# Exchange of the first and second layer-norm applications between the Vector and Pool engines, with the FFN down-projection moved to the other PSUM bank and the transpose of `x2_tm` moved ahead of `q2` in the step

A Trainium2 kernel in raw Bass, reviewed for correctness before it was run.

## The reference

~~~python
import numpy as np
import jax
import jax.numpy as jnp
def _softmax(x, axis=-1):
    return jax.nn.softmax(x, axis=axis)
def _gelu(x):
    return jax.nn.gelu(x, approximate=True)
def _silu(x):
    return jax.nn.silu(x)
def _sigmoid(x):
    return jax.nn.sigmoid(x)
def _layernorm(x, axis=-1, eps=1e-05):
    m = jnp.mean(x, axis=axis, keepdims=True)
    v = jnp.var(x, axis=axis, keepdims=True)
    return (x - m) / jnp.sqrt(v + eps)
def _scatter_add(tgt, idx, src, axis=0):
    return tgt.at[idx].add(src)
def _segment_sum(src, seg, n):
    return jax.ops.segment_sum(src, seg, n)
kernel_name = 'mk_decoder_postln_d1_seqx_r4_f02ba1'
def setup_inputs(seed: int=0):
    np.random.seed(seed)
    _w = jnp.asarray
    def _rec_inputs():
        import jax
        import jax.numpy as jnp
        _rk = jax.random.key(seed)
        x = 7.22e-05 + 1 * jax.random.normal(jax.random.fold_in(_rk, 1), (16, 256, 256), jnp.float32)
        _lenS = 256 - jax.random.randint(jax.random.fold_in(_rk, 7), (16,), 0, max(1, 256 // 4) + 1, jnp.int32)
        _lenS2 = 256 - jax.random.randint(jax.random.fold_in(_rk, 8), (16,), 0, max(1, 256 // 4) + 1, jnp.int32)
        _ctx_1024P = jax.random.normal(jax.random.fold_in(_rk, 11), (16, 16, 256), jnp.float32)
        _ctx_1024c = jax.random.dirichlet(jax.random.fold_in(_rk, 511), 0.3 * jnp.ones((16,), jnp.float32), (16, 256))
        _ctx_1024t = jnp.einsum('bsk,bkd->bsd', _ctx_1024c, _ctx_1024P)
        _ctx_1024t = _ctx_1024t * jax.lax.rsqrt(jnp.mean(jnp.square(_ctx_1024t)) + 1e-12) * 0.953939
        ctx_1024 = 4.13588e-05 + 0.999923 * (_ctx_1024t + 0.3 * jax.random.normal(jax.random.fold_in(_rk, 611), (16, 256, 256), jnp.float32))
        itok_BxSx2_0_63 = jax.random.randint(jax.random.fold_in(_rk, 12), (16, 256, 2), 0, 64, jnp.int32)
        return (x, ctx_1024, itok_BxSx2_0_63)
    x, ctx_1024, itok_BxSx2_0_63 = _rec_inputs()
    def _L0_attn_setup():
        import jax, jax.numpy as jnp
        import numpy as np
        NUM_HEADS = 32
        EPS = 1e-15
        key = jax.random.key(seed)
        k1, k2, k3, k4 = jax.random.split(key, 4)
        B, N, C = (8, 1024, 256)
        x = jax.random.normal(k1, (B, N, C), dtype=jnp.float32)
        qkv_weight = jax.random.normal(k2, (3 * C, C), dtype=jnp.float32) * C ** (-0.5)
        proj_weight = jax.random.normal(k3, (C, C), dtype=jnp.float32) * C ** (-0.5)
        proj_bias = jax.random.normal(k4, (C,), dtype=jnp.float32) * 0.01
        return {'x': x, 'qkv_weight': qkv_weight, 'proj_weight': proj_weight, 'proj_bias': proj_bias}
    _L0_attn_all = _L0_attn_setup()
    _L0_attn_in = {k: v for k, v in _L0_attn_all.items() if k in ('qkv_weight', 'proj_weight', 'proj_bias')}
    del _L0_attn_all
    def _L0_xattn_setup():
        import jax, jax.numpy as jnp
        import numpy as np
        ROPE_BASE = 100.0
        def _rope1d(tok, pos):
            D = tok.shape[-1]
            inv_freq = 1.0 / ROPE_BASE ** (jnp.arange(0, D, 2, dtype=jnp.float32) / D)
            ang = pos[..., None].astype(jnp.float32) * inv_freq
            cos = jnp.concatenate([jnp.cos(ang), jnp.cos(ang)], -1)[:, None]
            sin = jnp.concatenate([jnp.sin(ang), jnp.sin(ang)], -1)[:, None]
            x1, x2 = jnp.split(tok, 2, axis=-1)
            rot = jnp.concatenate([-x2, x1], -1)
            return tok * cos.astype(tok.dtype) + rot * sin.astype(tok.dtype)
        def _rope2d(tok, pos):
            t_y, t_x = jnp.split(tok, 2, axis=-1)
            return jnp.concatenate([_rope1d(t_y, pos[..., 0]), _rope1d(t_x, pos[..., 1])], -1)
        key0 = jax.random.key(seed)
        ks = jax.random.split(key0, 10)
        B, Nq, Nk, C, H = (4, 512, 512, 256, 16)
        s = 1.0 / np.sqrt(C)
        return {'query': jax.random.normal(ks[0], (B, Nq, C), jnp.float32), 'key': jax.random.normal(ks[1], (B, Nk, C), jnp.float32), 'value': jax.random.normal(ks[2], (B, Nk, C), jnp.float32), 'qpos': jax.random.randint(ks[3], (B, Nq, 2), 0, 64), 'kpos': jax.random.randint(ks[4], (B, Nk, 2), 0, 64), 'Wq': jax.random.normal(ks[5], (C, C), jnp.float32) * s, 'Wk': jax.random.normal(ks[6], (C, C), jnp.float32) * s, 'Wv': jax.random.normal(ks[7], (C, C), jnp.float32) * s, 'Wo': jax.random.normal(ks[8], (C, C), jnp.float32) * s, 'bo': jax.random.normal(ks[9], (C,), jnp.float32) * 0.01}
    _L0_xattn_all = _L0_xattn_setup()
    _L0_xattn_in = {k: v for k, v in _L0_xattn_all.items() if k in ('Wq', 'Wk', 'Wv', 'Wo', 'bo')}
    del _L0_xattn_all
    def _L0_ffn_setup():
        import jax, jax.numpy as jnp
        import numpy as np
        D_MODEL, D_FF, RANK = (256, 1024, 64)
        B, S = (4, 1024)
        key = jax.random.key(seed)
        ks = jax.random.split(key, 7)
        return {'x': jax.random.normal(ks[0], (B, S, D_MODEL), dtype=jnp.float32), 'U1': jax.random.normal(ks[1], (D_MODEL, RANK), dtype=jnp.float32) * 0.02, 'V1': jax.random.normal(ks[2], (RANK, D_FF), dtype=jnp.float32) * 0.02, 'b1': jnp.zeros((D_FF,), dtype=jnp.float32), 'U2': jax.random.normal(ks[3], (D_FF, RANK), dtype=jnp.float32) * 0.02, 'V2': jax.random.normal(ks[4], (RANK, D_MODEL), dtype=jnp.float32) * 0.02, 'b2': jnp.zeros((D_MODEL,), dtype=jnp.float32)}
    _L0_ffn_all = _L0_ffn_setup()
    _L0_ffn_in = {k: v for k, v in _L0_ffn_all.items() if k in ('U1', 'V1', 'b1', 'U2', 'V2', 'b2')}
    del _L0_ffn_all
    return {'x': x, 'ctx_1024': ctx_1024, 'itok_BxSx2_0_63': itok_BxSx2_0_63, 'L0_attn_qkv_weight': _L0_attn_in['qkv_weight'], 'L0_attn_proj_weight': _L0_attn_in['proj_weight'], 'L0_attn_proj_bias': _L0_attn_in['proj_bias'], 'L0_xattn_Wq': _L0_xattn_in['Wq'], 'L0_xattn_Wk': _L0_xattn_in['Wk'], 'L0_xattn_Wv': _L0_xattn_in['Wv'], 'L0_xattn_Wo': _L0_xattn_in['Wo'], 'L0_xattn_bo': _L0_xattn_in['bo'], 'L0_ffn_U1': _L0_ffn_in['U1'], 'L0_ffn_V1': _L0_ffn_in['V1'], 'L0_ffn_b1': _L0_ffn_in['b1'], 'L0_ffn_U2': _L0_ffn_in['U2'], 'L0_ffn_V2': _L0_ffn_in['V2'], 'L0_ffn_b2': _L0_ffn_in['b2']}
def reference(x, ctx_1024, itok_BxSx2_0_63, L0_attn_qkv_weight, L0_attn_proj_weight, L0_attn_proj_bias, L0_xattn_Wq, L0_xattn_Wk, L0_xattn_Wv, L0_xattn_Wo, L0_xattn_bo, L0_ffn_U1, L0_ffn_V1, L0_ffn_b1, L0_ffn_U2, L0_ffn_V2, L0_ffn_b2):
    import jax
    import jax.numpy as jnp
    def _L0_attn_ref(x, qkv_weight, proj_weight, proj_bias):
        import jax, jax.numpy as jnp
        import numpy as np
        NUM_HEADS = 32
        EPS = 1e-15
        B, N, C = x.shape
        H = NUM_HEADS
        D = C // H
        qkv = jax.nn.relu(jnp.einsum('bnc,oc->bno', x, qkv_weight))
        qkv = qkv.reshape(B, N, 3, H, D)
        q, k, v = (qkv[:, :, 0], qkv[:, :, 1], qkv[:, :, 2])
        v_pad = jnp.concatenate([v, jnp.ones((B, N, H, 1), dtype=v.dtype)], axis=-1)
        vk = jnp.einsum('bnhe,bnhd->bhed', v_pad.astype(jnp.float32), k.astype(jnp.float32))
        vk_q = jnp.einsum('bhed,bnhd->bnhe', vk, q.astype(jnp.float32))
        proj_input = (vk_q[..., :D] / (vk_q[..., D:] + EPS)).astype(qkv.dtype)
        proj_input = proj_input.reshape(B, N, C)
        y = jnp.einsum('bnc,oc->bno', proj_input, proj_weight) + proj_bias
        return y
    def _L0_xattn_ref(query, key, value, qpos, kpos, Wq, Wk, Wv, Wo, bo):
        import jax, jax.numpy as jnp
        import numpy as np
        ROPE_BASE = 100.0
        def _rope1d(tok, pos):
            D = tok.shape[-1]
            inv_freq = 1.0 / ROPE_BASE ** (jnp.arange(0, D, 2, dtype=jnp.float32) / D)
            ang = pos[..., None].astype(jnp.float32) * inv_freq
            cos = jnp.concatenate([jnp.cos(ang), jnp.cos(ang)], -1)[:, None]
            sin = jnp.concatenate([jnp.sin(ang), jnp.sin(ang)], -1)[:, None]
            x1, x2 = jnp.split(tok, 2, axis=-1)
            rot = jnp.concatenate([-x2, x1], -1)
            return tok * cos.astype(tok.dtype) + rot * sin.astype(tok.dtype)
        def _rope2d(tok, pos):
            t_y, t_x = jnp.split(tok, 2, axis=-1)
            return jnp.concatenate([_rope1d(t_y, pos[..., 0]), _rope1d(t_x, pos[..., 1])], -1)
        B, Nq, C = query.shape
        H = 16
        D = C // H
        scale = D ** (-0.5)
        q = (query @ Wq.T).reshape(B, Nq, H, D).transpose(0, 2, 1, 3)
        k = (key @ Wk.T).reshape(B, key.shape[1], H, D).transpose(0, 2, 1, 3)
        v = (value @ Wv.T).reshape(B, value.shape[1], H, D).transpose(0, 2, 1, 3)
        q = _rope2d(q.astype(jnp.float16), qpos).astype(jnp.float32)
        k = _rope2d(k.astype(jnp.float16), kpos).astype(jnp.float32)
        scores = jnp.einsum('bhqd,bhkd->bhqk', q, k) * scale
        attn = jax.nn.softmax(scores, axis=-1)
        x = jnp.einsum('bhqk,bhkd->bhqd', attn, v)
        x = x.transpose(0, 2, 1, 3).reshape(B, Nq, C)
        return x @ Wo.T + bo
    def _L0_ffn_ref(x, U1, V1, b1, U2, V2, b2):
        import jax, jax.numpy as jnp
        import numpy as np
        D_MODEL, D_FF, RANK = (256, 1024, 64)
        B, S = (4, 1024)
        P = jnp.einsum('bsd,dr->bsr', x, U1)
        H = jax.nn.gelu(jnp.einsum('bsr,rf->bsf', P, V1) + b1)
        Q = jnp.einsum('bsf,fr->bsr', H, U2)
        return jnp.einsum('bsr,rd->bsd', Q, V2) + b2
    x = _layernorm(x + _L0_attn_ref(x, L0_attn_qkv_weight, L0_attn_proj_weight, L0_attn_proj_bias), axis=-1)
    x = _layernorm(x + _L0_xattn_ref(x, ctx_1024, ctx_1024, itok_BxSx2_0_63, itok_BxSx2_0_63, L0_xattn_Wq, L0_xattn_Wk, L0_xattn_Wv, L0_xattn_Wo, L0_xattn_bo), axis=-1)
    x = _layernorm(x + _L0_ffn_ref(x, L0_ffn_U1, L0_ffn_V1, L0_ffn_b1, L0_ffn_U2, L0_ffn_V2, L0_ffn_b2), axis=-1)
    return x
_drawn_inputs = setup_inputs
def setup_inputs(seed=0):
    import zlib
    import numpy as np
    out = dict(_drawn_inputs(seed))
    spreads = {'L0_ffn_b1': (0.0, 0.8), 'L0_ffn_b2': (0.0, 0.8)}
    factors = {'L0_attn_proj_bias': 7.435,
     'L0_xattn_bo': 6.253,
     'L0_ffn_U1': 8.0,
     'L0_ffn_V1': 8.0,
     'L0_ffn_U2': 8.0,
     'L0_ffn_V2': 8.0}
    for name, (base, spread) in spreads.items():
        noise = np.random.default_rng([zlib.crc32(name.encode()), seed]).standard_normal(out[name].shape)
        drawn = base * np.exp(spread * noise) if base else spread * noise
        out[name] = jnp.asarray(drawn.astype(out[name].dtype))
    for name, factor in factors.items():
        out[name] = (out[name] * factor).astype(out[name].dtype)
    return out
~~~

## The kernel before

This version passed the check below.

Parts that the change does not touch are left out, as marked.

~~~python
from contextlib import ExitStack
import numpy as np
import concourse.bass as bass
from concourse import mybir
F32 = mybir.dt.float32
F32R = mybir.dt.float32r
F16 = mybir.dt.float16
I32 = mybir.dt.int32
U32 = mybir.dt.uint32
ALU = mybir.AluOpType
ACT = mybir.ActivationFunctionType
AX = mybir.AxisListType
P = 128
B, T, C = 16, 256, 256
TT = T // P
CC = C // P
H1, D1 = 32, 8
G1 = P // D1
H2, D2 = 16, 16
HG = 6
NG = -(-H2 // HG)
QR = HG * D2
HEADS = [h for g in range(CC) for h in range(8 * g, 8 * g + HG)] + [h for h in range(H2) if h % 8 >= HG]
NQ = 8
HC = 4
HP = 32
VW = P + G1
R, F = 64, 1024
FB = 512
NFB = B * T // FB
NF = F // P
SCALE = float(D2) ** -0.5
LN_EPS = 1e-5
DEN_EPS = 1e-15
MAX_UNIT = 256.0
MAX_CLAMP = 1.6e7
MAGIC = 1.5 * 2.0 ** 23
TWO_PI = 2 * np.pi
PI_A = 6.28125
PI_B = float(np.float32(np.float32((TWO_PI - PI_A) * 2 ** 20).round() / 2 ** 20))
PI_C = float(np.float32(TWO_PI - PI_A - PI_B))
HALF_PI = float(np.float32(np.pi / 2))
PI_LOW = 3.1415925
def wait(eng, sem, value):
    if not isinstance(value, int) or value > 0:
        eng.wait_ge(sem, value)
def build(nc, a):
    ctx = ExitStack()
    with ctx:
        def sb(name, shape, dt=F32):
            return ctx.enter_context(nc.sbuf_tensor(name, shape, dt))
        def pb(name, shape, dt=F32):
            return ctx.enter_context(nc.psum_tensor(name, shape, dt))
        def sem(name):
            return ctx.enter_context(nc.semaphore(name))
# ... lines 56 to 97 left out
        den1 = sb("den1", [P, TT, CC, G1])
        rden1 = sb("rden1", [P, TT, CC, G1])
        lin_tm = sb("lin_tm", [P, TT, C])
        lin_fm = sb("lin_fm", [P, CC, T])
        xb_tm = sb("xb_tm", [P, TT, C])
        y1 = sb("y1", [P, TT, C])
        st1 = sb("st1", [P, TT, 6])
        mv1 = sb("mv1", [P, TT, 2])
        ve1 = sb("ve1", [P, TT])
        nm1 = sb("nm1", [P, TT])
        rs1 = sb("rs1", [P, TT])
        x1_tm = sb("x1_tm", [P, TT, C])
        x1b = sb("x1b", [P, 2, TT, C])
        x1_fm = parts("x1_fm", [P, CC, T])
        k16 = sb("k16", [P, CC, T], F16)
        q16 = sb("q16", [P, CC, T], F16)
        rot, k_rot = sb("rot", [P, CC, T], F16), sb("k_rot", [P, CC, T], F16)
        q_cos, k_cos = sb("q_cos", [P, CC, T], F16), sb("k_cos", [P, CC, T], F16)
        q_sin, k_sin = sb("q_sin", [P, CC, T], F16), sb("k_sin", [P, CC, T], F16)
# ... lines 117 to 147 left out
        SC = [pb(f"SC{i}", [P, HC, T]) for i in range(2)]
        FR = [pb(f"FR{i}", [P, 512]) for i in range(2)]
        BK = [pb(f"BK{i}", [P, 512]) for i in range(2)]
# ... lines 151 to 195 left out
        def wait_apart(eng, sem, value):
            wait(eng, sem, value)
            eng.sem_inc(s_apart, 1)
        N_W_REST = 9
        N_ONES, N_ZEROS = 3, 7
        N_K_DMA = H2
        LAST = B - 1
# ... lines 203 to 209 left out
        N_STAGED = [16, 16, 16, 16, 32, 32]
        N_MAIN = 4
        block = ctx.enter_context(nc.Block())
        @block.sync
        def _(sp):
            def load_x(m, par):
                wait(sp, s_xs, m - 1)
                sp.dma_start(x_fm[:, par], a["x_fm"][bass.ds(m, 1)].rearrange("o p c t -> (o p) c t")
                             ).then_inc(s_x_fm[par], 16)
                wait(sp, s_cs, m - 1)
                sp.dma_start(c_fm[:, par], a["c_fm"][bass.ds(m, 1)].rearrange("o p c t -> (o p) c t")
                             ).then_inc(s_c_fm[par], 16)
                wait(sp, s_xb, m - 1)
                sp.dma_start(x_tm[:, par], a["x_tm"][bass.ds(m, 1)].rearrange("o p c t -> (o p) c t")
                             ).then_inc(s_x_tm[par], 16)
            def place_k(n, par):
                wait_apart(sp, s_k_rope, n + 1)
                wait(sp, s_s2_mm, NQ * (n - 1))
                for i, h in enumerate(HEADS):
                    src, dst = D2 * (h % 8), D2 * (i % HG)
# ... lines 230 to 265 left out
            def keep(p, par):
                sp.wait_ge(s_x2b, p + 2)
                sp.dma_start(a["x2"][bass.ds(p, 1)].rearrange("o p t c -> (o p) t c"), x2b[:, par]
                             ).then_inc(s_x2_out, 16)
                wait_apart(sp, s_x2_out, 16 * (p + 1))
            def step(b, par, ahead=True, tail=True):
                if ahead:
                    load_x(b + 2, par)
# ... lines 274 to 305 left out
        def _(pool):
            def split_in(m, h, par, src, dst, loaded, used, s_hi, s_lo):
                wait(pool, loaded[par], 16 * (h + 1))
                wait_apart(pool, *used)
                hi, lo, x = flat(dst[0][:]), flat(dst[1][:]), flat(src[:, par])
                pool.tensor_scalar(hi, x, 1.0, 0.0, ALU.mult, ALU.add).then_inc(s_hi, 1)
                pool.wait_ge(s_hi, m + 1)
                pool.tensor_tensor(lo, x, hi.bitcast(F32), ALU.subtract).then_inc(s_lo, 1)
            def split_x(m, h, par):
                split_in(m, h, par, x_fm, xs_fm, s_x_fm, (s_q1_mm, m), s_x_hi, s_xs)
            def split_c(m, h, par):
                split_in(m, h, par, c_fm, cs_fm, s_c_fm, (s_v2_mm, m), s_c_hi, s_cs)
            def residual_bias(m, h, par):
                pool.wait_ge(s_x_tm[par], 16 * (h + 1))
                wait(pool, s_proj_ev, m)
                pool.tensor_tensor(xb_tm[:], x_tm[:, par], b_p1[:].unsqueeze(1).broadcast_to([P, TT, C]),
                                   ALU.add).then_inc(s_xb, 1)
            def rope_k(n, h, par):
                cos, sin = (t[:, bass.ds(n * T, T)].unsqueeze(1).broadcast_to([P, CC, T]) for t in (cos_t, sin_t))
                pool.wait_ge(s_k2_ev, n + 1)
                pool.tensor_tensor(k_cos[:], k16[:], cos, ALU.mult).then_inc(s_k_part, 1)
                pool.wait_ge(s_k_rot, n + 1)
                pool.tensor_tensor(k_sin[:], k_rot[:], sin, ALU.mult).then_inc(s_k_part, 1)
                wait(pool, s_k_placed[par], 16 * N_K_DMA * h)
                pool.wait_ge(s_k_part, 2 * n + 2)
                pool.tensor_tensor(k_rope[:, par], k_cos[:], k_sin[:], ALU.add).then_inc(s_k_rope, 1)
            def norm1(n):
                pool.wait_ge(s_ve1, 2 * n + 2)
                pool.tensor_tensor(rs1[:], ve1[:], minus_half[:], ALU.pow).then_inc(s_rs1, 1)
                wait_apart(pool, s_rs1, n + 1)
                for t in range(TT):
                    pool.tensor_scalar(x1_tm[:, t], y1[:, t], nm1[:, t:t + 1], rs1[:, t:t + 1],
                                       ALU.add, ALU.mult).then_inc(s_x1, 1)
            def residual2(n, par):
                pool.wait_ge(s_x1, 2 * n + 2)
                wait(pool, s_wo_ev, n - 1)
                pool.tensor_tensor(x1b[:, par], x1_tm[:], b_o2[:].unsqueeze(1).broadcast_to([P, TT, C]),
                                   ALU.add).then_inc(s_x1b, 1)
            def rstd2(p):
                pool.wait_ge(s_ve2, p + 1)
                pool.tensor_tensor(rs2[:], ve2[:], minus_half[:], ALU.pow).then_inc(s_rs2, 1)
            def keep_x2(p, par):
                pool.wait_ge(s_x2, 2 * p + 2)
                if isinstance(p, int):
                    wait(pool, s_x2_out, 16 * (p - 1))
                pool.tensor_tensor(x2b[:, par], x2_tm[:],
                                   b_ff2[:].unsqueeze(1).broadcast_to([P, TT, C]), ALU.add).then_inc(s_x2b, 1)
            def step(b, h, h_ahead, par, front=True, tail=True, ahead=True):
                if front:
                    rope_k(b + 1, h, 1 - par)
                if ahead:
                    split_x(b + 2, h_ahead, par)
                    split_c(b + 2, h_ahead, par)
                if tail:
                    rstd2(b - 1)
                if front:
                    norm1(b + 1)
                if tail:
                    keep_x2(b - 1, 1 - par)
                if front:
                    residual2(b + 1, 1 - par)
                if ahead:
                    residual_bias(b + 2, h_ahead, par)
            pool.sem_inc(s_x2b, 1)
            pool.memset(minus_half[:], -0.5).then_inc(s_half, 1)
            pool.memset(kv1_tm[:], 1.0).then_inc(s_ones, 1)
            split_x(0, 0, 0)
            split_c(0, 0, 0)
            for i in range(2):
                pool.memset(v_aug[i][:], 1.0).then_inc(s_ones, 1)
                pool.memset(k_blk[i][0:QR].bitcast(F32), 0.0).then_inc(s_zeros, 1)
            pool.wait_ge(s_w_rest, 16 * N_W_REST)
            pool.wait_ge(s_half, 1)
            residual_bias(0, 0, 0)
            split_x(1, 0, 1)
            pool.wait_ge(s_tab_in, 32)
            rope_k(0, 0, 0)
            norm1(0)
            split_c(1, 0, 1)
            residual2(0, 0)
            residual_bias(1, 0, 1)
            for k in (4, 5):
                pool.wait_ge(s_w_hi, k + 1)
                src, hi, lo = split[k]
                pool.tensor_tensor(lo, src, hi.bitcast(F32), ALU.subtract).then_inc(s_ff_lo, 1)
            step(0, 0, 1, 0, tail=False)
            with pool.Fori(0, 6) as i:
                step(2 * i + 1, i + 1, i + 1, 1)
                step(2 * i + 2, i + 1, i + 2, 0)
            step(B - 3, (B - 2) // 2, (B - 1) // 2, 1)
            step(B - 2, (B - 1) // 2, None, 0, ahead=False)
            step(LAST, None, None, 1, front=False, ahead=False)
            rstd2(LAST)
            keep_x2(LAST, 1)
            def norm3(i):
                for h in range(2):
                    pool.wait_ge(s_ve3, 4 * i + 2 * h + 2)
                    pool.tensor_tensor(rs3[:, h], ve3[:, h], minus_half[:], ALU.pow).then_inc(s_rs3, 1)
                    wait_apart(pool, s_rs3, 2 * i + h + 1)
                    if not isinstance(i, int) or i > 0:
                        wait_apart(pool, s_out[h], 16 * i)
                    for t in range(TT):
                        pool.tensor_scalar(y_out[:, h, t], y3[:, h, t], nm3[:, h, t:t + 1], rs3[:, h, t:t + 1],
                                           ALU.add, ALU.mult).then_inc(s_y, 1)
            norm3(0)
            with pool.Fori(1, NFB) as i:
                norm3(i)
        @block.scalar
        def _(act):
# ... lines 415 to 419 left out
            def weights_hi(k):
                act.wait_ge(s_stage[k], N_STAGED[k])
                src, hi, _ = split[k]
                act.activation(hi, src, ACT.Copy).then_inc(s_w_hi, 1)
            weights_hi(0)
            act.wait_ge(s_ang, 8)
# ... lines 426 to 432 left out
            def ev_q1(n):
                act.wait_ge(s_q1_mm, n + 1)
                act.activation(q1_fm[:].rearrange("p c t -> p (c t)"), FR[0][:], ACT.Relu).then_inc(s_q1_ev, 1)
            def ev_kv1(n, t):
                act.wait_ge(s_kv1_mm, 2 * n + t + 1)
                act.activation(kv1_tm[:, t, :, 0:P], (FR[1], BK[1])[t][:].rearrange("p (c e) -> p c e", e=P),
                               ACT.Relu).then_inc(s_kv1_ev, 1)
            def ev_v2(n, par):
                act.wait_ge(s_v2_mm, n + 1)
                act.activation(v_aug[par][:, :, :, 0:D2],
                               BK[0][:].rearrange("p (t h d) -> p t h d", t=TT, h=H2),
                               ACT.Copy).then_inc(s_v2_ev, 1)
            def ev_k2(n):
                act.wait_ge(s_k2_mm, n + 1)
                wait(act, s_k_rope, n)
                act.activation(flat(k16[:]), BK[0][:], ACT.Copy).then_inc(s_k2_ev, 1)
            def ev_q2(n):
                act.wait_ge(s_q2_mm, n + 1)
                wait(act, s_q_rope, n)
                act.activation(flat(q16[:]), FR[1][:], ACT.Copy).then_inc(s_q2_ev, 1)
            def ev_pv(b):
                act.wait_ge(s_pv_mm, NQ * (b + 1))
                act.activation(o_fm[:, 2:4].rearrange("p q t -> p (q t)"), BK[1][:], ACT.Copy).then_inc(s_pv_ev, 1)
            def ev_lint(n):
                act.wait_ge(s_lint_mm, n + 1)
                act.activation(lin_fm[:].rearrange("p c t -> p (c t)"), FR[0][:], ACT.Copy).then_inc(s_lint_ev, 1)
            def ev_att(p):
                act.wait_ge(s_att_mm, p + 1)
                act.activation(att_fm[:].rearrange("p c t -> p (c t)"), BK[0][:], ACT.Copy).then_inc(s_attt_ev, 1)
            def ev_x1(n):
                act.wait_ge(s_x1t_mm, n + 1)
                act.activation(flat(x1_fm[0][:]), FR[0][:], ACT.Copy).then_inc(s_x1_hi, 1)
            def ev_x2t(p):
                act.wait_ge(s_x2t_mm, p + 1)
                act.activation(x2_fm[:].rearrange("p c t -> p (c t)"), FR[0][:], ACT.Copy).then_inc(s_x2t_ev, 1)
            def ev_p(p):
                act.wait_ge(s_p_mm, p + 1)
                act.activation(p_hi[R:P], FR[1][R:P, 0:T], ACT.Copy).then_inc(s_p_hi, 1)
                act.activation(p_fm[0:R, bass.ds(p * T, T)], FR[1][0:R, 0:T], ACT.Copy).then_inc(s_p_hi, 1)
            def exp_chunk(b, j):
                act.wait_ge(s_s2_mm, NQ * b + j + 1)
                wait(act, s_pv_mm, NQ * b + j - 3)
                act.activation(probs[:, j % 4], SC[j % 2][:], ACT.Exp, scale=SCALE).then_inc(s_exp, 1)
            def step(b, par, front=True, tail=True):
                if front:
                    ev_k2(b + 1)
                    ev_kv1(b + 1, 0)
                    ev_kv1(b + 1, 1)
                    ev_q1(b + 1)
                if tail:
                    ev_att(b - 1)
                if front:
                    ev_v2(b + 1, 1 - par)
                    ev_lint(b + 1)
                for j in range(NQ):
                    exp_chunk(b, j)
                    if j == 5 and front:
                        ev_x1(b + 1)
                if front:
                    ev_q2(b + 1)
                if tail:
                    ev_x2t(b - 1)
                    ev_p(b - 1)
                ev_pv(b)
            act.sem_inc(s_x2t_ev, 1)
            ev_kv1(0, 0)
            ev_kv1(0, 1)
            ev_q1(0)
            ev_k2(0)
            ev_v2(0, 0)
            ev_lint(0)
# ... lines 504 to 509 left out
            act.wait_ge(s_ff_lo, 2)
            step(0, 0, tail=False)
            with act.Fori(0, 7) as i:
                step(2 * i + 1, 1)
# ... lines 514 to 519 left out
            def gelu(i, f):
                wait(act, s_u2_mm, NF * i + f + 1)
                act.wait_ge(s_h_mm, NF * i + f + 1)
                act.activation(gel[:, f % 4], SC[f % 4 // 2][:].rearrange("p h t -> p (h t)")[
                    :, FB * (f % 2):FB * (f % 2) + FB], ACT.Gelu_apprx_tanh,
                    bias=b_ff1[:, f:f + 1]).then_inc(s_gelu, 1)
            def ev_qf(i):
                act.wait_ge(s_u2_mm, NF * i + NF + 4)
                act.activation(qf_fm[0][:], BK[0][:], ACT.Copy).then_inc(s_qf_hi, 1)
            for f in range(NF):
                gelu(0, f)
# ... lines 531 to 537 left out
        def _(dve):
            dve.wait_ge(s_pos, 16 * 4)
            dve.tensor_copy(ang[:], pos[:]).then_inc(s_ang, 1)
            dve.wait_ge(s_ang, 1)
            dve.tensor_scalar(ang[:], ang[:], freq[:, 0:1], None, ALU.mult).then_inc(s_ang, 1)
            dve.wait_ge(s_ang, 2)
            for k, quarter in enumerate((0.0, 0.25)):
                dve.tensor_scalar(turns[:, k], ang[:], 1.0 / TWO_PI, quarter, ALU.mult, ALU.add)
            dve.memset(nmax[:], 0.0).then_inc(s_ang, 1)
            dve.wait_ge(s_ang, 3)
            dve.tensor_scalar(turns[:], turns[:], MAGIC, -MAGIC, ALU.add, ALU.add).then_inc(s_ang, 1)
            dve.wait_ge(s_ang, 4)
            dve.scalar_tensor_tensor(red[:], turns[:], -PI_A, ang[:].unsqueeze(1).broadcast_to([P, 2, T]),
                                     ALU.mult, ALU.add).then_inc(s_ang, 1)
            dve.wait_ge(s_ang, 5)
            dve.scalar_tensor_tensor(red[:], turns[:], -PI_B, red[:], ALU.mult, ALU.add).then_inc(s_ang, 1)
            dve.wait_ge(s_ang, 6)
            dve.scalar_tensor_tensor(red[:], turns[:], -PI_C, red[:], ALU.mult, ALU.add).then_inc(s_ang, 1)
            dve.wait_ge(s_ang, 7)
            dve.tensor_scalar(red[:, 0], red[:, 0], PI_LOW, -PI_LOW, ALU.min, ALU.max)
            dve.tensor_scalar(red[:, 1], red[:, 1], HALF_PI, None, ALU.add).then_inc(s_red, 1)
            dve.wait_ge(s_red, 1)
            dve.tensor_scalar(red[:, 1], red[:, 1], PI_LOW, -PI_LOW, ALU.min, ALU.max).then_inc(s_ang, 1)
            def weights_lo(k):
                dve.wait_ge(s_w_hi, k + 1)
                src, hi, lo = split[k]
                dve.tensor_tensor(lo, src, hi.bitcast(F32), ALU.subtract).then_inc(s_w_lo, 1)
            for k in range(N_MAIN):
                weights_lo(k)
# ... lines 567 to 573 left out
            def vk(n):
                dve.wait_ge(s_vk_mm, n + 1)
                dve.tensor_tensor(vk_sb[:], FR[1][:, 0:CC * VW].rearrange("p (c e) -> p c e", c=CC), vk_mask[:],
                                  ALU.mult).then_inc(s_vk_ev, 1)
            def lin(n):
                den = [FR[t][:, 0:CC * VW].rearrange("p (c e) -> p c e", c=CC) for t in range(TT)]
                for t in range(TT):
                    dve.wait_ge(s_lin_mm, 2 * n + t + 1)
                    dve.tensor_scalar(den1[:, t], den[t][:, :, P:VW], DEN_EPS, None, ALU.add).then_inc(s_lin_den, 1)
                dve.wait_ge(s_lin_den, 3 * n + 2)
                dve.reciprocal(rden1[:], den1[:]).then_inc(s_lin_den, 1)
# ... lines 585 to 598 left out
            def rope_q(n, par):
                wait_apart(dve, s_q2_ev, n + 1)
                turn_halves(rot, q16, s_q_rot)
                cos, sin = (t[:, bass.ds(n * T, T)].unsqueeze(1).broadcast_to([P, CC, T]) for t in (cos_t, sin_t))
                dve.tensor_tensor(q_cos[:], q16[:], cos, ALU.mult).then_inc(s_q_part, 1)
                dve.wait_ge(s_q_rot, n + 1)
                dve.tensor_tensor(q_sin[:], rot[:], sin, ALU.mult).then_inc(s_q_part, 1)
                wait(dve, s_s2_mm, NQ * (n - 1))
                dve.wait_ge(s_q_part, 2 * n + 2)
                dve.tensor_tensor(q_grp[par][0:QR, 0:CC], q_cos[0:QR], q_sin[0:QR], ALU.add)
                for c in range(CC):
                    rows = slice((P - QR) * c, (P - QR) * (c + 1))
                    ins = dve.tensor_tensor(q_grp[par][rows, CC], q_cos[QR:P, c], q_sin[QR:P, c], ALU.add)
                ins.then_inc(s_q_rope, 1)
            def add1(n):
                dve.wait_ge(s_proj_mm, n + 1)
                dve.wait_ge(s_xb, n + 1)
                wait(dve, s_x1, 2 * n)
                dve.tensor_tensor(y1[:], FR[1][:].rearrange("p (t c) -> p t c", t=TT), xb_tm[:], ALU.add
                                  ).then_inc(s_proj_ev, 1)
            def stats(y, ready, st, s_st, mv, s_mv, base):
                dve.wait_ge(*ready)
                for t in range(TT):
                    dve.bn_stats(st[:, t], y[:, t]).then_inc(s_st, 1)
                for t in range(TT):
                    wait_apart(dve, s_st, base + t + 1)
                    dve.bn_aggr(mv[:, t], st[:, t]).then_inc(s_mv, 1)
                dve.wait_ge(s_mv, base + TT)
            def stats1(n):
                stats(y1, (s_proj_ev, n + 1), st1, s_st1, mv1, s_mv1, 2 * n)
                dve.tensor_scalar(ve1[:], mv1[:, :, 1], LN_EPS, None, ALU.add).then_inc(s_ve1, 1)
                dve.tensor_scalar(nm1[:], mv1[:, :, 0], -1.0, None, ALU.mult).then_inc(s_ve1, 1)
            def ev_x1(n):
                dve.wait_ge(s_x1_hi, n + 1)
                dve.tensor_tensor(flat(x1_fm[1][:]), FR[0][:], flat(x1_fm[0][:]).bitcast(F32), ALU.subtract
                                  ).then_inc(s_x1t_ev, 1)
            def ev_p(p):
                dve.wait_ge(s_p_hi, 2 * p + 2)
                dve.tensor_tensor(p_fm[R:P, bass.ds(p * T, T)], FR[1][R:P, 0:T], p_hi[R:P].bitcast(F32),
                                  ALU.subtract).then_inc(s_p_ev, 1)
            def row_max(b, c):
                t, q = c // HC, c % HC
                dve.wait_ge(s_s1_mm, NQ * b + c + 1)
                dve.tensor_reduce(nmax[:, t, HC * q:HC * q + HC], SC[c % 2][:], AX.X, ALU.max, negate=True
                                  ).then_inc(s_max, 1)
            def shift(b):
                dve.wait_ge(s_max, NQ * b + NQ)
                dve.tensor_scalar(nmax_c[:], nmax[:], MAX_CLAMP, -MAX_CLAMP, ALU.min, ALU.max).then_inc(s_shift_part, 1)
                dve.wait_ge(s_shift_part, 2 * b + 1)
                src = nmax_c[:].rearrange("p t (g h) -> p (t g) h", g=NG)
                out = shift16[:].rearrange("p t g r -> p (t g) r")
                dve.tensor_scalar(out[:, :, 0:HG], src, 1.0 / MAX_UNIT, None, ALU.mult).then_inc(s_shift_part, 1)
                dve.wait_ge(s_shift_part, 2 * b + 2)
                dve.scalar_tensor_tensor(out[:, :, HG:2 * HG], out[:, :, 0:HG], -MAX_UNIT, src,
                                         ALU.mult, ALU.add).then_inc(s_shift, 1)
            def ev_shift(b, par):
                dve.wait_ge(s_shift_mm, b + 1)
# ... lines 656 to 661 left out
            def att_norm(p):
# ... lines 663 to 666 left out
                for k, t in enumerate((1, 0)):
                    dve.wait_ge(s_rden2, 2 * p + k + 1)
                    dve.tensor_tensor(att_tm[:, t].rearrange("p (h d) -> p h d", h=H2), o[t][:, :, 0:D2],
                                      rden2[:, t].unsqueeze(2).broadcast_to([P, H2, D2]), ALU.mult
                                      ).then_inc(s_att_ev, 1)
            def add2(p, par):
                dve.wait_ge(s_wo_mm, p + 1)
                dve.wait_ge(s_x1b, p + 1)
                dve.tensor_tensor(y2[:], BK[1][:].rearrange("p (t c) -> p t c", t=TT), x1b[:, par], ALU.add
                                  ).then_inc(s_wo_ev, 1)
            def stats2(p):
                stats(y2, (s_wo_ev, p + 1), st2, s_st2, mv2, s_mv2, 2 * p)
                dve.tensor_scalar(ve2[:], mv2[:, :, 1], LN_EPS, None, ALU.add).then_inc(s_ve2, 1)
            def norm2(p):
                dve.wait_ge(s_rs2, p + 1)
                dve.wait_ge(s_x2b, p + 1)
                for t in range(TT):
                    dve.tensor_scalar(x2_tm[:, t], y2[:, t], mv2[:, t, 0:1], rs2[:, t:t + 1],
                                      ALU.subtract, ALU.mult).then_inc(s_x2, 1)
            def step(b, par, front=True, tail=True):
                for c in range(NQ):
                    row_max(b, c)
                    if c == 2:
                        if tail:
                            att_norm(b - 1)
                        if front:
                            k_halves(b + 1)
                    if c == 6 and front:
                        vk(b + 1)
                shift(b)
                if front:
                    lin(b + 1)
                ev_shift(b, par)
                if tail:
                    add2(b - 1, 1 - par)
                    stats2(b - 1)
                if front:
                    add1(b + 1)
                    stats1(b + 1)
                if tail:
                    norm2(b - 1)
                ev_pv(b)
                if front:
                    ev_x1(b + 1)
                    rope_q(b + 1, 1 - par)
                if tail:
                    ev_p(b - 1)
            vk(0)
            lin(0)
            k_halves(0)
            add1(0)
            stats1(0)
            ev_x1(0)
            dve.wait_ge(s_tab_in, 32)
            rope_q(0, 0)
            dve.sem_inc(s_p_ev, 1)
            dve.wait_ge(s_ff_lo, 2)
            step(0, 0, tail=False)
            with dve.Fori(0, 7) as i:
                step(2 * i + 1, 1)
                step(2 * i + 2, 0)
            step(LAST, 1, front=False)
            att_norm(LAST)
            add2(LAST, 1)
            stats2(LAST)
            norm2(LAST)
            ev_p(LAST)
            dve.sem_inc(s_qf_ev, 1)
            dve.sem_inc(s_y3, 2)
            def ffn_block(i):
                dve.wait_ge(s_qf_hi, i + 1)
                dve.tensor_tensor(qf_fm[1][:], BK[0][:], qf_fm[0][:].bitcast(F32), ALU.subtract
                                  ).then_inc(s_qf_ev, 1)
                for h in range(2):
                    dve.wait_ge(s_ff_mm, 2 * i + h + 1)
                    dve.wait_ge(s_x2_in[h], 16 * (i + 1))
                    if not isinstance(i, int) or i > 0:
                        dve.wait_ge(s_y, 4 * i - 2 + 2 * h)
                    dve.tensor_tensor(y3[:, h], FR[h][:].rearrange("p (t c) -> p t c", t=TT), x2_blk[:, h], ALU.add
                                      ).then_inc(s_y3, 1)
                for h in range(2):
                    stats(y3[:, h], (s_y3, 2 * i + h + 3), st3[:, h], s_st3, mv3[:, h], s_mv3, 4 * i + 2 * h)
                    dve.tensor_scalar(ve3[:, h], mv3[:, h, :, 1], LN_EPS, None, ALU.add).then_inc(s_ve3, 1)
                    dve.tensor_scalar(nm3[:, h], mv3[:, h, :, 0], -1.0, None, ALU.mult).then_inc(s_ve3, 1)
            ffn_block(0)
            with dve.Fori(1, NFB) as i:
                ffn_block(i)
        @block.tensor
        def _(pe):
# ... lines 756 to 758 left out
                        mm = pe.matmul(out, lhs(i, c), rhs(j, c), start=(c + k == 0), stop=(c + k == CC + 1))
                return mm
            def feature_major(out, w, col, x):
                for o in range(CC):
                    mm = product(out[:, o * T:(o + 1) * T],
                                 lambda i, c: w[i][:, c, col + o * P:col + (o + 1) * P], lambda i, c: x[i][:, c])
                return mm
            def q1(n):
                wait(pe, s_x1t_ev, n)
                wait(pe, s_x2t_ev, n - 1)
                feature_major(FR[0], w_qkv1, 0, xs_fm).then_inc(s_q1_mm, 1)
            def kv1(n, t):
                if t == 0:
                    pe.wait_ge(s_xs, n + 1)
                    wait(pe, s_q2_ev, n)
                    wait(pe, s_p_ev, n - 1)
                else:
                    wait(pe, s_att_ev, 2 * (n - 1))
                product((FR[1], BK[1])[t][:], lambda i, c: xs_fm[i][:, c, t * P:(t + 1) * P],
                        lambda i, c: w_qkv1[i][:, c, C:3 * C]).then_inc(s_kv1_mm, 1)
            def v2(n, tail):
                if tail:
                    pe.wait_ge(s_attt_ev, n - 1)
                else:
                    pe.wait_ge(s_k2_ev, n + 1)
                for t in range(TT):
# ... lines 785 to 787 left out
            def k2(n):
                pe.wait_ge(s_cs, n + 1)
                if isinstance(n, int) and n == 1:
                    pe.wait_ge(s_v2_ev, n)
                else:
                    wait(pe, s_pv_ev, 2 * (n - 1))
                feature_major(BK[0], w_k2, 0, cs_fm).then_inc(s_k2_mm, 1)
            def vk(n):
# ... lines 796 to 829 left out
            def x1_t(n):
                pe.wait_ge(s_x1, 2 * n + 2)
                turn(FR[0], x1_tm, s_x1t_mm)
            def q2(n):
                pe.wait_ge(s_x1t_ev, n + 1)
                pe.wait_ge(s_proj_ev, n + 1)
                feature_major(FR[1], w_q2, 0, x1_fm).then_inc(s_q2_mm, 1)
            def scores1(b, c, h, par):
                t, q = c // HC, c % HC
# ... lines 839 to 841 left out
                if c < 2:
                    wait(pe, s_exp, NQ * b - 1 + c)
                else:
                    pe.wait_ge(s_max, NQ * b + c - 1)
# ... lines 846 to 872 left out
            def pv(b, j, par, front):
# ... lines 874 to 881 left out
                if j == 4:
                    wait(pe, s_wo_ev, b)
                for k in range(HC):
                    mm = pe.matmul(BK[q // 2][HP * k:HP * (k + 1), (q % 2) * T:(q % 2 + 1) * T],
                                   v_aug[par][:, t, HC * q + k], probs[:, j % 4, k],
                                   start=(t == 0), stop=(t == TT - 1))
                mm.then_inc(s_pv_mm, 1)
            def o_t(p, t, front=False):
                pe.wait_ge(s_pv_ev, 2 * p + 2)
                if front and t == 0:
# ... lines 892 to 901 left out
                mm = project(BK[1], att_fm, w_o2, t)
                if t == TT - 1:
                    mm.then_inc(s_wo_mm, 1)
            def x2_t(p, front):
                pe.wait_ge(s_x2, 2 * p + 2)
                if front:
                    pe.wait_ge(s_x1t_ev, p + 3)
                else:
                    pe.wait_ge(s_x1t_ev, B)
                    pe.wait_ge(s_x2t_ev, p + 1)
                turn(FR[0], x2_tm, s_x2t_mm)
            def p_ff(p, front):
                pe.wait_ge(s_x2t_ev, p + 2)
                if front:
                    pe.wait_ge(s_q2_ev, p + 3)
                else:
                    pe.wait_ge(s_q2_ev, B)
                    pe.wait_ge(s_p_ev, p + 1)
                for c in range(CC):
                    for k in range(2):
                        mm = pe.matmul(FR[1][R * k:R * k + R, 0:T], w_u1[:, c], x2_fm[:, c],
                                       start=(c == 0), stop=(c == CC - 1))
                mm.then_inc(s_p_mm, 1)
            def step(b, h, par, front=True, tail=True):
                n, p = b + 1, b - 1
                scores1(b, 0, h, par)
                scores1(b, 1, h, par)
                if front:
                    k2(n)
                scores1(b, 2, h, par)
                if tail:
                    o_t(p, 1)
                    o_t(p, 0, front)
# ... lines 935 to 953 left out
                shift_t(b)
                if tail:
                    wo(p, 0)
                if front:
                    lin_t(n)
                if tail:
                    wo(p, 1)
                scores2(b, 0, par)
                if front:
                    proj1(n, 0)
                    proj1(n, 1)
                scores2(b, 1, par)
                for j in range(2, NQ):
                    scores2(b, j, par)
                    pv(b, j - 2, par, front)
                    if j == 5 and front:
                        x1_t(n)
                if front:
                    q2(n)
                if tail:
                    x2_t(p, front)
                    p_ff(p, front)
                pv(b, NQ - 2, par, front)
                pv(b, NQ - 1, par, front)
            pe.wait_ge(s_w_lo, 1)
            kv1(0, 0)
            kv1(0, 1)
            q1(0)
            pe.wait_ge(s_w_lo, N_MAIN)
            k2(0)
            vk(0)
            lin(0, 0)
            lin(0, 1)
            v2(0, False)
            pe.wait_ge(s_front_const, 32)
            lin_t(0)
# ... lines 990 to 993 left out
            q2(0)
            step(0, 0, 0, tail=False)
            with pe.Fori(0, 7) as i:
                step(2 * i + 1, i, 1)
                step(2 * i + 2, i + 1, 0)
            step(LAST, LAST // 2, 1, front=False)
            o_t(LAST, 1)
            o_t(LAST, 0)
            att_t(LAST)
            wo(LAST, 0)
            wo(LAST, 1)
            x2_t(LAST, False)
            p_ff(LAST, False)
            pe.sem_inc(s_u2_mm, 4)
            pe.wait_ge(s_ff_lo, 2)
            pe.wait_ge(s_p_ev, B + 1)
            def h_ff(i, f):
                wait_apart(pe, s_gelu, NF * i + f + 1)
                out = SC[f % 4 // 2][:].rearrange("p h t -> p (h t)")[:, FB * (f % 2):FB * (f % 2) + FB]
                for k in range(2):
                    mm = pe.matmul(out, w_v1[k][:, f * P:(f + 1) * P], p_fm[:, bass.ds(i * FB, FB)],
                                   start=(k == 0), stop=(k == 1))
                mm.then_inc(s_h_mm, 1)
# ... lines 1017 to 1023 left out
            def v2_ff(i):
                pe.wait_ge(s_qf_ev, i + 2)
                for h in range(2):
# ... lines 1027 to 1032 left out
                    mm.then_inc(s_ff_mm, 1)
            def ffn_block(i, first=False):
                for f in range(0, NF, 2):
                    h_ff(i, f)
# ... lines 1037 to 1046 left out
def kernel(**inputs):
# ... lines 1048 to 1061 left out
    arrays = {
# ... lines 1063 to 1084 left out
        "freq": np.tile(np.repeat(inv_freq, B), 2).reshape(P, 1).astype(np.float32),
# ... lines 1086 to 1088 left out
    aps = {k: nc.dram_tensor(f"in_{k}", v.shape, mybir.dt.from_np(v.dtype), kind="ExternalInput").ap()
           for k, v in arrays.items()}
    aps["rope"] = nc.dram_tensor("rope_tables", (2, 2, 2, 4, B * T), F16, kind="Internal").ap()
    aps["x2"] = nc.dram_tensor("x2_kept", (B, P, TT, C), F32, kind="Internal").ap()
    aps["out"] = nc.dram_tensor("out_0", (B, P, TT, C), F32, kind="ExternalOutput").ap()
# ... lines 1094 to 1098 left out
~~~

## The change

The first layer norm's apply moves to the Vector engine, with Pool giving only its reciprocal standard deviation, so that `x1_tm` is ready sooner for the transpose and the query projection. The second layer norm's apply moves to Pool, with a negated mean `nm2` prepared by the Vector engine. The transpose of `x2_tm` now goes before `q2`, and `p_ff` writes `FR[0]` instead of `FR[1]`, so it no longer waits for the query evacuation. Semaphore counts and bank waits are adjusted to match.

~~~diff
--- before.py
+++ after.py
@@ -103,9 +103,9 @@
         y1 = sb("y1", [P, TT, C])
         st1 = sb("st1", [P, TT, 6])
         mv1 = sb("mv1", [P, TT, 2])
         ve1 = sb("ve1", [P, TT])
-        nm1 = sb("nm1", [P, TT])
+        nm2 = sb("nm2", [P, TT])
         rs1 = sb("rs1", [P, TT])
         x1_tm = sb("x1_tm", [P, TT, C])
         x1b = sb("x1b", [P, 2, TT, C])
         x1_fm = parts("x1_fm", [P, CC, T])
@@ -328,23 +328,23 @@
                 pool.tensor_tensor(k_sin[:], k_rot[:], sin, ALU.mult).then_inc(s_k_part, 1)
                 wait(pool, s_k_placed[par], 16 * N_K_DMA * h)
                 pool.wait_ge(s_k_part, 2 * n + 2)
                 pool.tensor_tensor(k_rope[:, par], k_cos[:], k_sin[:], ALU.add).then_inc(s_k_rope, 1)
-            def norm1(n):
-                pool.wait_ge(s_ve1, 2 * n + 2)
+            def rstd1(n):
+                pool.wait_ge(s_ve1, n + 1)
                 pool.tensor_tensor(rs1[:], ve1[:], minus_half[:], ALU.pow).then_inc(s_rs1, 1)
-                wait_apart(pool, s_rs1, n + 1)
-                for t in range(TT):
-                    pool.tensor_scalar(x1_tm[:, t], y1[:, t], nm1[:, t:t + 1], rs1[:, t:t + 1],
-                                       ALU.add, ALU.mult).then_inc(s_x1, 1)
             def residual2(n, par):
                 pool.wait_ge(s_x1, 2 * n + 2)
                 wait(pool, s_wo_ev, n - 1)
                 pool.tensor_tensor(x1b[:, par], x1_tm[:], b_o2[:].unsqueeze(1).broadcast_to([P, TT, C]),
                                    ALU.add).then_inc(s_x1b, 1)
-            def rstd2(p):
-                pool.wait_ge(s_ve2, p + 1)
+            def norm2(p):
+                pool.wait_ge(s_ve2, 2 * p + 2)
                 pool.tensor_tensor(rs2[:], ve2[:], minus_half[:], ALU.pow).then_inc(s_rs2, 1)
+                wait_apart(pool, s_rs2, p + 1)
+                for t in range(TT):
+                    pool.tensor_scalar(x2_tm[:, t], y2[:, t], nm2[:, t:t + 1], rs2[:, t:t + 1],
+                                       ALU.add, ALU.mult).then_inc(s_x2, 1)
             def keep_x2(p, par):
                 pool.wait_ge(s_x2, 2 * p + 2)
                 if isinstance(p, int):
                     wait(pool, s_x2_out, 16 * (p - 1))
@@ -356,11 +356,11 @@
                 if ahead:
                     split_x(b + 2, h_ahead, par)
                     split_c(b + 2, h_ahead, par)
                 if tail:
-                    rstd2(b - 1)
-                if front:
-                    norm1(b + 1)
+                    norm2(b - 1)
+                if front:
+                    rstd1(b + 1)
                 if tail:
                     keep_x2(b - 1, 1 - par)
                 if front:
                     residual2(b + 1, 1 - par)
@@ -379,9 +379,9 @@
             residual_bias(0, 0, 0)
             split_x(1, 0, 1)
             pool.wait_ge(s_tab_in, 32)
             rope_k(0, 0, 0)
-            norm1(0)
+            rstd1(0)
             split_c(1, 0, 1)
             residual2(0, 0)
             residual_bias(1, 0, 1)
             for k in (4, 5):
@@ -394,9 +394,9 @@
                 step(2 * i + 2, i + 1, i + 2, 0)
             step(B - 3, (B - 2) // 2, (B - 1) // 2, 1)
             step(B - 2, (B - 1) // 2, None, 0, ahead=False)
             step(LAST, None, None, 1, front=False, ahead=False)
-            rstd2(LAST)
+            norm2(LAST)
             keep_x2(LAST, 1)
             def norm3(i):
                 for h in range(2):
                     pool.wait_ge(s_ve3, 4 * i + 2 * h + 2)
@@ -466,10 +466,10 @@
                 act.wait_ge(s_x2t_mm, p + 1)
                 act.activation(x2_fm[:].rearrange("p c t -> p (c t)"), FR[0][:], ACT.Copy).then_inc(s_x2t_ev, 1)
             def ev_p(p):
                 act.wait_ge(s_p_mm, p + 1)
-                act.activation(p_hi[R:P], FR[1][R:P, 0:T], ACT.Copy).then_inc(s_p_hi, 1)
-                act.activation(p_fm[0:R, bass.ds(p * T, T)], FR[1][0:R, 0:T], ACT.Copy).then_inc(s_p_hi, 1)
+                act.activation(p_hi[R:P], FR[0][R:P, 0:T], ACT.Copy).then_inc(s_p_hi, 1)
+                act.activation(p_fm[0:R, bass.ds(p * T, T)], FR[0][0:R, 0:T], ACT.Copy).then_inc(s_p_hi, 1)
             def exp_chunk(b, j):
                 act.wait_ge(s_s2_mm, NQ * b + j + 1)
                 wait(act, s_pv_mm, NQ * b + j - 3)
                 act.activation(probs[:, j % 4], SC[j % 2][:], ACT.Exp, scale=SCALE).then_inc(s_exp, 1)
@@ -487,12 +487,13 @@
                 for j in range(NQ):
                     exp_chunk(b, j)
                     if j == 5 and front:
                         ev_x1(b + 1)
+                if tail:
+                    ev_x2t(b - 1)
                 if front:
                     ev_q2(b + 1)
                 if tail:
-                    ev_x2t(b - 1)
                     ev_p(b - 1)
                 ev_pv(b)
             act.sem_inc(s_x2t_ev, 1)
             ev_kv1(0, 0)
@@ -612,9 +613,8 @@
                 ins.then_inc(s_q_rope, 1)
             def add1(n):
                 dve.wait_ge(s_proj_mm, n + 1)
                 dve.wait_ge(s_xb, n + 1)
-                wait(dve, s_x1, 2 * n)
                 dve.tensor_tensor(y1[:], FR[1][:].rearrange("p (t c) -> p t c", t=TT), xb_tm[:], ALU.add
                                   ).then_inc(s_proj_ev, 1)
             def stats(y, ready, st, s_st, mv, s_mv, base):
                 dve.wait_ge(*ready)
@@ -626,16 +626,21 @@
                 dve.wait_ge(s_mv, base + TT)
             def stats1(n):
                 stats(y1, (s_proj_ev, n + 1), st1, s_st1, mv1, s_mv1, 2 * n)
                 dve.tensor_scalar(ve1[:], mv1[:, :, 1], LN_EPS, None, ALU.add).then_inc(s_ve1, 1)
-                dve.tensor_scalar(nm1[:], mv1[:, :, 0], -1.0, None, ALU.mult).then_inc(s_ve1, 1)
+            def norm1(n):
+                dve.wait_ge(s_rs1, n + 1)
+                wait(dve, s_x1b, n)
+                for t in range(TT):
+                    dve.tensor_scalar(x1_tm[:, t], y1[:, t], mv1[:, t, 0:1], rs1[:, t:t + 1],
+                                      ALU.subtract, ALU.mult).then_inc(s_x1, 1)
             def ev_x1(n):
                 dve.wait_ge(s_x1_hi, n + 1)
                 dve.tensor_tensor(flat(x1_fm[1][:]), FR[0][:], flat(x1_fm[0][:]).bitcast(F32), ALU.subtract
                                   ).then_inc(s_x1t_ev, 1)
             def ev_p(p):
                 dve.wait_ge(s_p_hi, 2 * p + 2)
-                dve.tensor_tensor(p_fm[R:P, bass.ds(p * T, T)], FR[1][R:P, 0:T], p_hi[R:P].bitcast(F32),
+                dve.tensor_tensor(p_fm[R:P, bass.ds(p * T, T)], FR[0][R:P, 0:T], p_hi[R:P].bitcast(F32),
                                   ALU.subtract).then_inc(s_p_ev, 1)
             def row_max(b, c):
                 t, q = c // HC, c % HC
                 dve.wait_ge(s_s1_mm, NQ * b + c + 1)
@@ -676,14 +681,9 @@
                                   ).then_inc(s_wo_ev, 1)
             def stats2(p):
                 stats(y2, (s_wo_ev, p + 1), st2, s_st2, mv2, s_mv2, 2 * p)
                 dve.tensor_scalar(ve2[:], mv2[:, :, 1], LN_EPS, None, ALU.add).then_inc(s_ve2, 1)
-            def norm2(p):
-                dve.wait_ge(s_rs2, p + 1)
-                dve.wait_ge(s_x2b, p + 1)
-                for t in range(TT):
-                    dve.tensor_scalar(x2_tm[:, t], y2[:, t], mv2[:, t, 0:1], rs2[:, t:t + 1],
-                                      ALU.subtract, ALU.mult).then_inc(s_x2, 1)
+                dve.tensor_scalar(nm2[:], mv2[:, :, 0], -1.0, None, ALU.mult).then_inc(s_ve2, 1)
             def step(b, par, front=True, tail=True):
                 for c in range(NQ):
                     row_max(b, c)
                     if c == 2:
@@ -702,10 +702,9 @@
                     stats2(b - 1)
                 if front:
                     add1(b + 1)
                     stats1(b + 1)
-                if tail:
-                    norm2(b - 1)
+                    norm1(b + 1)
                 ev_pv(b)
                 if front:
                     ev_x1(b + 1)
                     rope_q(b + 1, 1 - par)
@@ -715,8 +714,9 @@
             lin(0)
             k_halves(0)
             add1(0)
             stats1(0)
+            norm1(0)
             ev_x1(0)
             dve.wait_ge(s_tab_in, 32)
             rope_q(0, 0)
             dve.sem_inc(s_p_ev, 1)
@@ -728,9 +728,8 @@
             step(LAST, 1, front=False)
             att_norm(LAST)
             add2(LAST, 1)
             stats2(LAST)
-            norm2(LAST)
             ev_p(LAST)
             dve.sem_inc(s_qf_ev, 1)
             dve.sem_inc(s_y3, 2)
             def ffn_block(i):
@@ -764,15 +763,14 @@
                                  lambda i, c: w[i][:, c, col + o * P:col + (o + 1) * P], lambda i, c: x[i][:, c])
                 return mm
             def q1(n):
                 wait(pe, s_x1t_ev, n)
-                wait(pe, s_x2t_ev, n - 1)
+                wait(pe, s_p_ev, n - 1)
                 feature_major(FR[0], w_qkv1, 0, xs_fm).then_inc(s_q1_mm, 1)
             def kv1(n, t):
                 if t == 0:
                     pe.wait_ge(s_xs, n + 1)
                     wait(pe, s_q2_ev, n)
-                    wait(pe, s_p_ev, n - 1)
                 else:
                     wait(pe, s_att_ev, 2 * (n - 1))
                 product((FR[1], BK[1])[t][:], lambda i, c: xs_fm[i][:, c, t * P:(t + 1) * P],
                         lambda i, c: w_qkv1[i][:, c, C:3 * C]).then_inc(s_kv1_mm, 1)
@@ -907,20 +905,15 @@
                 if front:
                     pe.wait_ge(s_x1t_ev, p + 3)
                 else:
                     pe.wait_ge(s_x1t_ev, B)
-                    pe.wait_ge(s_x2t_ev, p + 1)
+                    pe.wait_ge(s_p_ev, p + 1)
                 turn(FR[0], x2_tm, s_x2t_mm)
-            def p_ff(p, front):
+            def p_ff(p):
                 pe.wait_ge(s_x2t_ev, p + 2)
-                if front:
-                    pe.wait_ge(s_q2_ev, p + 3)
-                else:
-                    pe.wait_ge(s_q2_ev, B)
-                    pe.wait_ge(s_p_ev, p + 1)
                 for c in range(CC):
                     for k in range(2):
-                        mm = pe.matmul(FR[1][R * k:R * k + R, 0:T], w_u1[:, c], x2_fm[:, c],
+                        mm = pe.matmul(FR[0][R * k:R * k + R, 0:T], w_u1[:, c], x2_fm[:, c],
                                        start=(c == 0), stop=(c == CC - 1))
                 mm.then_inc(s_p_mm, 1)
             def step(b, h, par, front=True, tail=True):
                 n, p = b + 1, b - 1
@@ -967,13 +960,14 @@
                     scores2(b, j, par)
                     pv(b, j - 2, par, front)
                     if j == 5 and front:
                         x1_t(n)
+                if tail:
+                    x2_t(p, front)
                 if front:
                     q2(n)
                 if tail:
-                    x2_t(p, front)
-                    p_ff(p, front)
+                    p_ff(p)
                 pv(b, NQ - 2, par, front)
                 pv(b, NQ - 1, par, front)
             pe.wait_ge(s_w_lo, 1)
             kv1(0, 0)
@@ -1002,9 +996,9 @@
             att_t(LAST)
             wo(LAST, 0)
             wo(LAST, 1)
             x2_t(LAST, False)
-            p_ff(LAST, False)
+            p_ff(LAST)
             pe.sem_inc(s_u2_mm, 4)
             pe.wait_ge(s_ff_lo, 2)
             pe.wait_ge(s_p_ev, B + 1)
             def h_ff(i, f):
~~~

## The check

The check is the build for the chip, then a run in the instruction-level simulator with its race detector on. The run must end, and the outputs must be finite and agree with the reference within bounds. The ways it can end:

A. it passes
B. a data race: two accesses to the same memory (SBUF, PSUM or DRAM) that nothing orders, a PSUM bank conflict among them
C. a semaphore race: a wait that different increments can meet, or an increment or clear that is not ordered with a wait and can change what the wait sees
D. deadlock or hang: instructions wait on each other for ever, whether the build finds the cycle, the simulator stops, or the run times out
E. NaN or inf turns up in an output or on the way
F. wrong values: finite, but they differ from the reference by more than the check allows
G. a read of memory that was never written or still holds another tile's data, or an access out of bounds
H. the build refuses the kernel: no space, an operand or instruction that the hardware rules do not allow, or a check of the builder such as low-precision accumulation
I. the chip stops the program with an error

## The review, before the run

Notation: in step b, n = b+1 and p = b-1.

**Counts.**
- `s_ve1` now gets one increment per n, and `rstd1` waits `n + 1`.
- `s_ve2` gets two (`ve2`, `nm2`), and `norm2` waits `2 * p + 2`.
- `s_x1` and `s_x2` still get two per batch; only the engine that raises them differs.
- `s_rs1` and `s_rs2` get one each, waited at `n + 1` and `p + 1`.
- The tail covers p = 14 in `step(LAST)` and p = 15 in `norm2(LAST)`.

**`x1_tm`.** Vector now writes it.
- Pool's `residual2(n-1)` is ordered by `wait(dve, s_x1b, n)`.
- PE's `x1_t(n-1)` is ordered through `ev_x1(n-1)`, which Vector has already waited for via `s_x1_hi`.

**`y1`, `mv1`, `rs1`, `ve1`.**
- The dropped `wait(dve, s_x1, 2 * n)` guarded Pool's reads of `y1`; those reads are now Vector's own, and `add1(n)` follows them through PE's `x1_t(n-1)`, ACT's `ev_x1(n-1)` and Vector's wait on `s_x1_hi`.
- Pool rewrites `rs1` only after `residual2(n-1)` has seen `s_x1` at 2n.
- Vector rewrites `ve1` only after `norm1(n-1)` has seen `s_rs1` at n.

**`y2`, `ve2`, `nm2`.** This is a new cross-engine hazard: `add2(p)` and `stats2(p)` overwrite what Pool's `norm2(p-1)` reads.
- Vector's `ev_p(p-1)` closes step p, before `add2(p)`.
- It waits `s_p_hi` at 2p, which follows ACT's `ev_p`, then `p_ff(p-1)`, then `x2_t(p-1)`, which waited `s_x2` at 2p. So the chain is closed, at LAST too.

**`x2_tm`.** Pool rewrites it after `s_ve2`.
- That increment follows `ev_p(p-1)` on Vector, so PE has finished reading.
- The other reader, `keep_x2(p-1)`, is earlier on Pool. The following `pow` and its `s_rs2` wait come in between. The old `x1_tm` pair `residual2`/`norm1` had the same form.

**`FR[0]`.** This is the place that deserves the least trust. The order is q1, lin, lin_t, x1_t, x2_t, p_ff, then the next q1.
- `x2_t` waits `s_x1t_ev` at p+3 = n+1, so Vector has read the x1 transpose.
- `p_ff` waits `s_x2t_ev` at p+2. That semaphore starts at 1, so this means `ev_x2t(p)` is done.
- `q1(n)` waits `s_p_ev` at n-1 = b. That one also starts at 1, so b means `ev_p(b-2)`, the bank's last reader.
- Without front, `x2_t` waits `s_p_ev` at p+1, which is `ev_p(p-1)`: 15 for p = 14 and 16 for p = 15.
- The FFN waits B+1 = 17 before it writes either bank.
- The two 64-partition groups of `p_ff` occupy different quadrants, so their interleaved starts do not clear each other. This is the zero-region rule in the Trainium skill's "PSUM — Partial Sum Buffer".

**`FR[1]`.** Its last writer is now `q2`, read only by ACT. `kv1` keeps `wait(pe, s_q2_ev, n)`, so losing `s_p_ev` there is sound.

**`p_hi`.** ACT's next write follows `ev_p(p-1)` through q1's `s_p_ev` wait, or through `x2_t`'s in the tail.

**Deadlock.**
- PE runs x2_t, q2, p_ff. ACT runs ev_x2t, ev_q2, ev_p, the same order.
- `x2_t` needs `ev_x1(n)` and `norm2(p)`. ACT does its `ev_x1` after exp chunk 5, before `ev_x2t`.
- Pool's `norm2(p)` needs `stats2(p)`, which precedes Vector's wait in `norm1(n)`. `rstd1(n)` follows `norm2(p)` on Pool, so Vector's wait is met.
- The Pool work ahead of it (`rope_k`, `split_x`, `split_c`) needs only PE work from before `x1_t`, and the old `norm2` already waited behind the same Pool work.
- In the prologue `rstd1(0)` precedes `residual2(0)`, and `norm1(0)` precedes `ev_x1(0)`.

**Numerics and legality.** Subtract mean then multiply, and add negated mean then multiply, are the two forms used before, exchanged. The fp32 pointer scalars are `[P, 1]`. `nm2` takes `nm1`'s slot, and no remaining visible line names `nm1`. `p_ff`'s new signature matches both calls.

The left-out lines (`shift_t`, `o_t`) could touch these banks. `shift_t` has to follow Vector's `shift(b)`, which comes after the previous `ev_p` and `rope_q`. `o_t` is likely not in FR, since `kv1(n, 0)`, which writes `FR[1]`, does not wait for `s_att_ev`.

Chances: A 86, B 6, C 2, D 3, E 0.5, F 1, G 0.5, H 1, I 0.
Forecast: A

## The result

The version passed the check.

## Which parts matter

Each of these was run through the same check:

- the change without its part at lines 911 to 1006 (from `pe.wait_ge(s_x2t_ev, p + 1)`) of the kernel before: gave wrong values ("output 0 (16, 256, 256): relative error 1.109e+00 (under 2e-2 is asked for); farthest at (9, 229, 124): 2.242947816848755 for -3.6949527263641357")

## Why

The run shown proves one point. The run left out the part from line 911 to line 1006. That restores the old PE order, the old `p_ff` with its `FR[1]` output, and the old tail wait of `x2_t`. The two `ev_p` functions kept the new operand `FR[0]`.

The projection then lands in `FR[1]`, where `ev_p` no longer looks. `ev_p` reads `FR[0][..., 0:T]`, where the last write was `turn(FR[0], x2_tm, s_x2t_mm)`. So `p_fm` is built from transposed `x2` values instead of P. These are written and finite, which fits the relative error of 1.109.

No race or hang came first. The semaphores still ordered every access; only the bank was wrong. Three places must therefore name one bank: `FR[0][R * k:R * k + R, 0:T]` in PE's `p_ff`, both activations in ACT's `ev_p`, and the subtraction in Vector's `ev_p`.

The other places rest on reading; no run isolates them.

**`y2` and `nm2`.** Pool now reads them in `norm2`, and Vector's `add2(p)` and `stats2(p)` rewrite them. Vector's `ev_p(p-1)` comes before `add2(p)` in its program and waits `s_p_hi` at 2p. Behind that stand ACT's `ev_p`, PE's `p_ff(p-1)`, and `x2_t(p-1)`, which waited `pe.wait_ge(s_x2, 2 * p + 2)`. Pool had finished its reads by then. Putting `add2` ahead of the previous `ev_p` would remove this chain, though another may remain (not run).

**`x1_tm`.** `wait(dve, s_x1b, n)` orders Vector's rewrite after Pool's `residual2(n-1)`. Without it, that pair would need another chain (not run). PE's earlier read is covered, since Vector's `ev_x1(n-1)` came after the transpose.

**`FR[0]`.** In step b, `q1(b+1)` waits `wait(pe, s_p_ev, n - 1)`, a value of b. The semaphore starts at 1, so this means that `ev_p(b-2)` is done, the bank's last reader. The old wait on `s_x2t_ev` would cover only `ev_x2t(b-2)`, which comes before `p_ff`. The printed lines of PE's `step` hold no call of `q1`, so it appears to stand in the part left out after `scores1(b, 2)`. The `s_max` wait of `scores1(b, 2)` needs Vector's `row_max(b, 0)`, which comes after `ev_p(b-2)` in Vector's program, so the wait on `s_p_ev` may not be needed (not run alone).

In the tail, `x2_t` waits `s_p_ev` at p+1. That order also follows from `s_x2`: `norm2(p)` needs `stats2(p)`, which Vector runs after `ev_p(p-1)`. The new wait states it directly and may not be needed (not run alone).

**`FR[1]`.** `q2` is its last writer before `kv1`, and `wait(pe, s_q2_ev, n)` covers ACT's read. Dropping `s_p_ev` there is safe because `p_ff` left the bank.

**Counts.** `s_ve1` now rises once per batch against `n + 1`, and `s_ve2` twice against `2 * p + 2`. Keeping `2 * n + 2` in `rstd1` would wait for an increment that comes only with the next batch. Vector would by then be held in `norm1` on `s_rs1`, so the two would hang (not run).

The evidence does not settle which of the waits are needed one by one, nor whether the new order gains time. The left-out run went back to `q2` before `x2_t` on PE while ACT kept its new order. It still ended, so that order is not needed to avoid a hang with `p_ff` on the old bank.

## On a chip

The simulator pass does not show the kernel on a chip, where a matmul that meets a Vector or Scalar access in one PSUM bank and quadrant raises an error and can give wrong data, as the Trainium skill's page "PSUM — Partial Sum Buffer" states. By the printed code, waits such as those on `s_p_ev`, `s_x2t_ev` and `s_q2_ev`, with the readers' waits on the matmul semaphores, order the changed accesses to `FR[0]` and `FR[1]`, but no chip run or timing is shown.

## The review in hindsight

The forecast was right. The most useful steps were the closed chain for `y2` ("Vector's `ev_p(p-1)` closes step p, before `add2(p)`") and the reading of `q1`'s wait with the starting increment counted: "That one also starts at 1, so b means `ev_p(b-2)`". The first names the order for a new cross-engine pair, the second for a changed wait.

One thing was passed over. The review treats `FR[0]` as a matter of order and zero regions, takes `ev_p` as its last reader, and does not show a check that the bank written by `p_ff` is the bank read in both `ev_p` functions. That agreement is what the left-out run broke, and it gave wrong values with all waits met. Comparing the operands in the three functions settles it before any run.

The note that PE and ACT have "the same order" is true, but the equal order is not shown to be what prevents a hang: the left-out run, with `p_ff` on the old bank, ended with the two orders different.

## What to carry to other kernels

When a result moves to another PSUM bank, check the operand of the writer and of every reader on every engine, apart from the semaphores. The run with the writer left on the old bank met all its waits and gave finite wrong values. Then take each wait whose semaphore was changed, count its starting increment, and name the last reader that the value stands for.
